# A change to a kernel

A Trainium2 kernel in Tile for eight cores. Each change is traced through the code before it is run; then its result is given, and at the end why.

## The inputs

From the reference program:

~~~python
kernel_name = 'mk_prb_d2_jaxref_r8_97765e'
~~~

The reference program's inputs, by name, type and shape, before any split over the cores:

~~~text
L0_attn_x: bfloat16 [4, 1024, 128]
L0_attn_wq: bfloat16 [128, 128]
L0_attn_aq: bfloat16 [16, 128]
L0_attn_bq: bfloat16 [128, 16]
L0_attn_wk: bfloat16 [128, 128]
L0_attn_ak: bfloat16 [16, 128]
L0_attn_bk: bfloat16 [128, 16]
L0_attn_wv: bfloat16 [128, 128]
L0_attn_av: bfloat16 [16, 128]
L0_attn_bv: bfloat16 [128, 16]
L0_attn_wo: bfloat16 [128, 128]
L0_attn_ao: bfloat16 [16, 128]
L0_attn_bo: bfloat16 [128, 16]
L0_ffn_Wr: bfloat16 [128, 8]
L0_ffn_W1: bfloat16 [8, 128, 512]
L0_ffn_W2: bfloat16 [8, 512, 128]
L0_ffn_W3: bfloat16 [8, 128, 512]
L1_attn_W: bfloat16 [768, 128]
L1_attn_b: bfloat16 [768]
L1_attn_Wd: bfloat16 [128, 256]
L1_ffn_gate_w: bfloat16 [128, 8]
L1_ffn_gate_b: bfloat16 [8]
L1_ffn_w1: bfloat16 [8, 128, 512]
L1_ffn_b1: bfloat16 [8, 512]
L1_ffn_w2: bfloat16 [8, 512, 128]
L1_ffn_b2: bfloat16 [8, 128]
~~~

## The kernel

This version passes the check below.

~~~python
import concourse.bass as bass
from concourse import mybir
from concourse.masks import make_identity
AF = mybir.ActivationFunctionType
ALU = mybir.AluOpType
BF = mybir.dt.bfloat16
F32 = mybir.dt.float32
U32 = mybir.dt.uint32
AX = mybir.AxisListType
ET = mybir.EngineType
GROUPS = [
    [(0, 0, 512)],
    [(1, 0, 448), (7, 448, 64)],
    [(2, 0, 384), (6, 384, 128)],
    [(3, 0, 320), (5, 320, 192)],
    [(4, 0, 256)],
]
def input_shard_spec():
    return {"L0_attn_x": (("core_a", "core_b"), None, None)}
def kernel(tc, ins, outs):
    nc = tc.nc
    V, S, G, T = nc.vector, nc.scalar, nc.gpsimd, nc.tensor
    with tc.sbuf_pool(name="cst", bufs=1) as cst, tc.sbuf_pool(name="wk", bufs=2) as wk:
        _body(tc, nc, V, S, G, T, cst, wk, ins, outs)
def _body(tc, nc, V, S, G, T, cst, wk, ins, outs):
    ins = {k: v[tuple(slice(None) for _ in v.shape)] for k, v in ins.items()}
    pid_sp = nc.sync.partition_id()
    x_all = cst.tile([128, 8, 128], BF, name="x_all")
    nc.sync.dma_start(out=x_all[:], in_=ins["L0_attn_x"].rearrange("b (p c) d -> p (b c) d", p=128))
    x_own = cst.tile([128, 4, 128], BF, name="x_own")
    xo_src = ins["L0_attn_x"].rearrange("b (m h r c) d -> (b h) m r (c d)", h=2, r=16, c=4)
    nc.sync.dma_start(out=x_own[:].rearrange("p c d -> p (c d)"), in_=xo_src[bass.ds(pid_sp % 2, 1)])
    w4 = cst.tile([128, 4, 128], BF, name="w4")
    a4 = cst.tile([16, 4, 128], BF, name="a4")
    b4 = cst.tile([128, 4, 16], BF, name="b4")
    for i, n in enumerate("qkvo"):
        nc.gpsimd.dma_start(out=w4[:, i, :], in_=ins["L0_attn_w" + n])
        nc.gpsimd.dma_start(out=a4[:, i, :], in_=ins["L0_attn_a" + n])
        nc.gpsimd.dma_start(out=b4[:, i, :], in_=ins["L0_attn_b" + n])
    wr_b = cst.tile([128, 2, 8], BF, name="wr_b")
    nc.sync.dma_start(out=wr_b[:, 0, :], in_=ins["L0_ffn_Wr"])
    nc.sync.dma_start(out=wr_b[:, 1, :], in_=ins["L1_ffn_gate_w"])
    W1 = cst.tile([128, 8, 512], BF, name="W1")
    W3 = cst.tile([128, 8, 512], BF, name="W3")
    W2 = cst.tile([128, 8, 4, 128], BF, name="W2")
    U1 = cst.tile([128, 8, 512], BF, name="U1")
    U2 = cst.tile([128, 8, 4, 128], BF, name="U2")
    for e in range(0, 8, 2):
        nc.sync.dma_start(out=W1[:, e:e + 2], in_=ins["L0_ffn_W1"][e:e + 2].rearrange("e d f -> d e f"))
        nc.sync.dma_start(out=W3[:, e:e + 2], in_=ins["L0_ffn_W3"][e:e + 2].rearrange("e d f -> d e f"))
        nc.sync.dma_start(out=W2[:, e:e + 2], in_=ins["L0_ffn_W2"][e:e + 2].rearrange("e (p b) d -> p e b d", b=4))
    wg = cst.tile([128, 6, 128], BF, name="wg")
    nc.sync.dma_start(out=wg[:], in_=ins["L1_attn_W"].rearrange("(k p) d -> p k d", p=128))
    wd = cst.tile([128, 256], BF, name="wd")
    nc.sync.dma_start(out=wd[:], in_=ins["L1_attn_Wd"])
    bg_b = cst.tile([128, 6], BF, name="bg_b")
    nc.sync.dma_start(out=bg_b[:], in_=ins["L1_attn_b"].rearrange("(k p) -> p k", p=128))
    gb_b = cst.tile([1, 8], BF, name="gb_b")
    nc.sync.dma_start(out=gb_b[:], in_=ins["L1_ffn_gate_b"].unsqueeze(0))
    b1_b = cst.tile([128, 8, 4], BF, name="b1_b")
    nc.sync.dma_start(out=b1_b[:], in_=ins["L1_ffn_b1"].rearrange("e (p b) -> p e b", b=4))
    b2_b = cst.tile([8, 128], BF, name="b2_b")
    nc.sync.dma_start(out=b2_b[:], in_=ins["L1_ffn_b2"])
    for e in range(0, 8, 4):
        nc.sync.dma_start(out=U1[:, e:e + 4], in_=ins["L1_ffn_w1"][e:e + 4].rearrange("e d f -> d e f"))
        nc.sync.dma_start(out=U2[:, e:e + 4], in_=ins["L1_ffn_w2"][e:e + 4].rearrange("e (p b) d -> p e b d", b=4))
    id_f = cst.tile([128, 128], F32, name="id_f")
    make_identity(nc, id_f[:])
    id_b = cst.tile([128, 128], BF, name="id_b")
    G.tensor_copy(id_b[:], id_f[:])
    msk2 = cst.tile([128, 2, 64], BF, name="msk2")
    G.memset(msk2[:], 1.0)
    G.affine_select(out=msk2[:], in_=msk2[:], pattern=[[64, 2], [1, 64]], compare_op=ALU.is_ge, fill=0.0, base=0, channel_multiplier=-1)
    kmask = cst.tile([128, 4], F32, name="kmask")
    V.reduce_sum(out=kmask[:], in_=id_f[:].rearrange("p (i j d) -> p j i d", j=4, d=8), axis=AX.XY)
    iota8 = cst.tile([128, 8], F32, name="iota8")
    G.iota(iota8[:], pattern=[[1, 8]], base=0, channel_multiplier=0, allow_small_or_imprecise_dtypes=True)
    vaug = cst.tile([128, 8, 4, 4, 32], BF, name="vaug")
    G.memset(vaug[:], 0.0)
    ones_j = cst.tile([128, 4, 32], BF, name="ones_j")
    G.memset(ones_j[:], 0.0)
    for j in range(4):
        G.memset(ones_j[:, j, 8 * j:8 * j + 8], 1.0)
    ones1 = cst.tile([1, 128], F32, name="ones1")
    G.memset(ones1[:], 1.0)
    pid_v = V.partition_id()
    h_v = pid_v % 2
    msk = cst.tile([128, 1, 64], BF, name="msk")
    V.tensor_copy(msk[:], msk2[:, bass.ds(h_v, 1), :])
    def ln_stats(x, n, name):
        st = wk.tile([128, 8, 6], F32, name="st", tag="st")
        mv = cst.tile([128, n, 2], F32, name=name + "mv")
        for c in range(n):
            V.bn_stats(out=st[:, c, :], in_=x[:, c, :])
        for c in range(n):
            V.bn_aggr(out=mv[:, c, :], in_=st[:, c, :])
        rs = cst.tile([128, n], F32, name=name + "rs")
        V.tensor_scalar(out=rs[:], in0=mv[:, :, 1], scalar1=1e-5, scalar2=None, op0=ALU.add)
        S.activation(rs[:], rs[:], AF.Ln)
        S.activation(rs[:], rs[:], AF.Exp, scale=-0.5)
        return mv, rs
    def ln_apply(out, x, mv, rs, n, engs):
        for c in range(n):
            engs[c % len(engs)].tensor_scalar(out=out[:, c, :], in0=x[:, c, :], scalar1=mv[:, c, 0:1], scalar2=rs[:, c:c + 1], op0=ALU.subtract, op1=ALU.mult)
    def own_xnT(psp, xn, name):
        pt = psp.tile([128, 4, 128], F32, name="pt", tag="m")
        for c in range(4):
            T.transpose(pt[:, c, :], xn[:, c, :], id_f[:])
        o32 = cst.tile([128, 512], F32, name=name + "32")
        o16 = cst.tile([128, 512], BF, name=name + "16")
        V.tensor_copy(o16[:].rearrange("d (p c) -> d c p", c=4), pt[:])
        S.copy(o32[:].rearrange("d (p c) -> d c p", c=4), pt[:])
        return o32, o16
    def router(psp, x32, wr, name, bias=None, eps=False):
        lg = psp.tile([128, 4, 8], F32, name="lg", tag="m")
        for c in range(4):
            T.matmul(lg[:, c, :], lhsT=x32[:, c::4], rhs=wr, start=True, stop=bias is None)
            if bias is not None:
                T.matmul(lg[:, c, :], lhsT=ones1[:], rhs=bias, start=False, stop=True)
        l = cst.tile([128, 4, 8], F32, name=name + "l")
        V.tensor_copy(l[:], lg[:])
        mx = cst.tile([128, 4, 8], F32, name=name + "mx")
        ix = cst.tile([128, 4, 8], U32, name=name + "ix")
        for c in range(4):
            V.max(out=mx[:, c, :], in_=l[:, c, :])
        for c in range(4):
            V.max_index(out=ix[:, c, :], in_max=mx[:, c, :], in_values=l[:, c, :])
        ixf = cst.tile([128, 4, 2], F32, name=name + "ixf")
        V.tensor_copy(ixf[:], ix[:, :, 0:2])
        ex = cst.tile([128, 4, 8], F32, name=name + "ex")
        V.tensor_tensor(out=ex[:], in0=mx[:], in1=mx[:, :, 0:1].broadcast_to([128, 4, 8]), op=ALU.subtract)
        S.activation(ex[:], ex[:], AF.Exp)
        den = cst.tile([128, 4, 1], F32, name=name + "den")
        V.tensor_tensor(out=den[:], in0=ex[:, :, 0:1], in1=ex[:, :, 1:2], op=ALU.add)
        if eps:
            sm = cst.tile([128, 4, 1], F32, name=name + "sm")
            V.reduce_sum(out=sm[:], in_=ex[:], axis=AX.X)
            V.scalar_tensor_tensor(out=den[:], in0=sm[:], scalar=1e-9, in1=den[:], op0=ALU.mult, op1=ALU.add)
        V.reciprocal(den[:], den[:])
        w = cst.tile([128, 4, 2], F32, name=name + "w")
        V.tensor_tensor(out=w[:], in0=ex[:, :, 0:2], in1=den[:].broadcast_to([128, 4, 2]), op=ALU.mult)
        cb = cst.tile([128, 4, 8], F32, name=name + "cb")
        cb2 = cst.tile([128, 4, 8], F32, name=name + "cb2")
        io = iota8[:].unsqueeze(1).broadcast_to([128, 4, 8])
        for k, t in ((0, cb), (1, cb2)):
            V.tensor_tensor(out=t[:], in0=io, in1=ixf[:, :, k:k + 1].broadcast_to([128, 4, 8]), op=ALU.is_equal)
            V.tensor_tensor(out=t[:], in0=t[:], in1=w[:, :, k:k + 1].broadcast_to([128, 4, 8]), op=ALU.mult)
        V.tensor_tensor(out=cb[:], in0=cb[:], in1=cb2[:], op=ALU.add)
        return cb
    acc = cst.tile([128, 4, 128], F32, name="acc")
    with tc.manual_schedule(engines={ET.Activation}):
        S.preload_act_table_set("natural_log_exp_and_others")
        with tc.psum_pool(name="psA", bufs=1) as psA:
            mv, rs = ln_stats(x_own, 4, "o")
            xn = cst.tile([128, 4, 128], F32, name="xn")
            ln_apply(xn, x_own, mv, rs, 4, [V])
            xo32, xo16 = own_xnT(psA, xn, "xo")
            wr = cst.tile([128, 2, 8], F32, name="wr")
            V.tensor_copy(wr[:], wr_b[:])
            cb = router(psA, xo32, wr[:, 0, :], "r0")
            mva, rsa = ln_stats(x_all, 8, "a")
            xna = cst.tile([128, 8, 128], BF, name="xna")
            ln_apply(xna, x_all, mva, rsa, 8, [V, G])
            pta = psA.tile([128, 8, 128], BF, name="pta", tag="m")
            for c in range(8):
                T.transpose(pta[:, c, :], xna[:, c, :], id_b[:])
            xaT = cst.tile([128, 1024], BF, name="xaT")
            V.tensor_copy(xaT[:].rearrange("d (p c) -> d c p", c=8), pta[:])
            bt = psA.tile([16, 4, 128], BF, name="bt", tag="m")
            for i in range(4):
                T.transpose(bt[:, i, :], b4[:, i, :], id_b[:])
            bT = cst.tile([16, 4, 128], BF, name="bT")
            V.tensor_scalar(out=bT[:], in0=bt[:], scalar1=1.0 / 16, scalar2=None, op0=ALU.mult)
            wt = psA.tile([128, 4, 128], F32, name="wt", tag="m")
            for i in range(4):
                T.matmul(wt[:, i, :], lhsT=w4[:, i, :], rhs=id_b[:], start=True, stop=False)
                T.matmul(wt[:, i, :], lhsT=a4[:, i, :], rhs=bT[:, i, :], start=False, stop=True)
            WT = cst.tile([128, 4, 128], BF, name="WT")
            V.tensor_copy(WT[:], wt[:])
            pq = psA.tile([128, 512], F32, name="pq", tag="hg", bufs=5)
            T.matmul(pq[:], lhsT=WT[:, 0, :], rhs=xo16[:], start=True, stop=True)
            QT = cst.tile([128, 512], BF, name="QT")
            V.tensor_copy(QT[:], pq[:])
            KT = cst.tile([128, 1024], BF, name="KT")
            for n in range(2):
                pk = psA.tile([128, 512], F32, name="pk", tag="hg", bufs=5)
                T.matmul(pk[:], lhsT=WT[:, 1, :], rhs=xaT[:, 512 * n:512 * n + 512], start=True, stop=True)
                V.tensor_copy(KT[:, 512 * n:512 * n + 512], pk[:])
            KTm = cst.tile([128, 4, 1024], BF, name="KTm")
            for j in range(4):
                V.tensor_scalar(out=KTm[:, j, :], in0=KT[:], scalar1=kmask[:, j:j + 1], scalar2=None, op0=ALU.mult)
            for n in range(2):
                pv = psA.tile([128, 4, 128], F32, name="pv", tag="hg", bufs=5)
                for k in range(4):
                    kb = 4 * n + k
                    T.matmul(pv[:, k, :], lhsT=xaT[:, 128 * kb:128 * kb + 128], rhs=WT[:, 2, :], start=True, stop=True)
                pvr = pv[:].rearrange("p k (i j d) -> p k i j d", j=4, d=8)
                for j in range(4):
                    V.tensor_copy(vaug[:, 4 * n:4 * n + 4, j, :, 8 * j:8 * j + 8], pvr[:, :, :, j, :])
            for e in range(8):
                y = psA.tile([128, 4, 128], F32, name="y", tag="y", bufs=2)
                for f in range(4):
                    ph = psA.tile([128, 512], F32, name="ph", tag="hg", bufs=5)
                    T.matmul(ph[:], lhsT=W1[:, e, f::4], rhs=xo16[:], start=True, stop=True)
                    pg = psA.tile([128, 512], F32, name="pg", tag="hg", bufs=5)
                    T.matmul(pg[:], lhsT=W3[:, e, f::4], rhs=xo16[:], start=True, stop=True)
                    sl = wk.tile([128, 512], BF, name="sl", tag="sl", bufs=4)
                    S.activation(sl[:], ph[:], AF.Silu)
                    ac = wk.tile([128, 512], BF, name="ac", tag="ac", bufs=4)
                    V.tensor_tensor(out=ac[:], in0=sl[:], in1=pg[:], op=ALU.mult)
                    for c in range(4):
                        T.matmul(y[:, c, :], lhsT=ac[:, c::4], rhs=W2[:, e, f, :], start=f == 0 and c == 0, stop=f == 3 and c == 3, skip_group_check=True)
                for c in range(4):
                    V.scalar_tensor_tensor(out=acc[:, c, :], in0=y[:, c, :], scalar=cb[:, c, e:e + 1], in1=x_own[:, c, :] if e == 0 else acc[:, c, :], op0=ALU.mult, op1=ALU.add)
        with tc.psum_pool(name="psB", bufs=1) as psB:
            ctx = psB.tile([128, 512], F32, name="ctx", tag="ctx")
            den = psB.tile([128, 512], F32, name="den", tag="den")
            for j in range(4):
                for gi, grp in enumerate(GROUPS):
                    wid = grp[-1][1] + grp[-1][2]
                    P = wk.tile([128, 4, 512], BF, name="P", tag="P", bufs=3)
                    for i2 in range(2):
                        sc = psB.tile([128, 2, 512], F32, name="sc", tag="sc", bufs=2)
                        for ii in range(2):
                            i = 2 * i2 + ii
                            for kb, off, n in grp:
                                T.matmul(sc[:, ii, off:off + n], lhsT=KTm[32 * i:32 * i + 32, j, 128 * kb:128 * kb + 128], rhs=QT[32 * i:32 * i + 32, 512 - n:512], start=True, stop=True)
                        S.activation(P[:, 2 * i2:2 * i2 + 2, 0:wid], sc[:, :, 0:wid], AF.Exp, bias=-25.0, scale=1.0 / 8.0 ** 0.5)
                    for kb, off, n in grp:
                        G.tensor_tensor(out=P[:, :, off:off + 64], in0=P[:, :, off:off + 64], in1=msk[:].broadcast_to([128, 4, 64]), op=ALU.mult)
                    first, last = (j == 0 and gi == 0), (j == 3 and gi == 4)
                    for kb, off, n in grp:
                        for i in range(4):
                            T.matmul(ctx[32 * i:32 * i + 32, 512 - n:512], lhsT=vaug[:, kb, j, i, :], rhs=P[:, i, off:off + n], start=first, stop=last, skip_group_check=True)
                        for i in range(4):
                            T.matmul(den[32 * i:32 * i + 32, 512 - n:512], lhsT=ones_j[:, j, :], rhs=P[:, i, off:off + n], start=first, stop=last, skip_group_check=True)
            S.preload_act_table_set("natural_log_exp_and_others")
            rden = cst.tile([128, 512], F32, name="rden")
            V.reciprocal(rden[:], den[:])
            cn = cst.tile([128, 512], BF, name="cn")
            V.tensor_tensor(out=cn[:], in0=rden[:], in1=ctx[:], op=ALU.mult)
            po = psB.tile([128, 4, 128], F32, name="po", tag="m")
            for c in range(4):
                T.matmul(po[:, c, :], lhsT=cn[:, c::4], rhs=WT[:, 3, :], start=True, stop=True)
            x1 = cst.tile([128, 4, 128], F32, name="x1")
            V.tensor_tensor(out=x1[:], in0=acc[:], in1=po[:], op=ALU.add)
        with tc.psum_pool(name="psC", bufs=1) as psC:
            wgp = psC.tile([128, 6, 128], BF, name="wgp", tag="m")
            for k in range(6):
                T.transpose(wgp[:, k, :], wg[:, k, :], id_b[:])
            WgT = cst.tile([128, 6, 128], BF, name="WgT")
            V.tensor_copy(WgT[:], wgp[:])
            wdp = psC.tile([128, 2, 128], BF, name="wdp", tag="m")
            for k in range(2):
                T.transpose(wdp[:, k, :], wd[:, 128 * k:128 * k + 128], id_b[:])
            WdT = cst.tile([128, 2, 128], BF, name="WdT")
            V.tensor_scalar(out=WdT[:], in0=wdp[:], scalar1=0.5, scalar2=None, op0=ALU.mult)
            bgh = cst.tile([128, 6], F32, name="bgh")
            V.tensor_scalar(out=bgh[:], in0=bg_b[:], scalar1=0.5, scalar2=None, op0=ALU.mult)
            bgp = cst.tile([128, 6], F32, name="bgp")
            V.tensor_scalar(out=bgp[:], in0=bg_b[:], scalar1=0.5, scalar2=None, op0=ALU.add)
            gbf = cst.tile([1, 8], F32, name="gbf")
            V.tensor_copy(gbf[:], gb_b[:])
            b1f = cst.tile([128, 8, 4], F32, name="b1f")
            V.tensor_copy(b1f[:], b1_b[:])
            b2f = cst.tile([8, 128], F32, name="b2f")
            V.tensor_copy(b2f[:], b2_b[:])
            mv1, rs1 = ln_stats(x1, 4, "n1")
            xn1 = cst.tile([128, 4, 128], F32, name="xn1")
            ln_apply(xn1, x1, mv1, rs1, 4, [V])
            xp32, xp16 = own_xnT(psC, xn1, "xp")
            cb1 = router(psC, xp32, wr[:, 1, :], "r1", bias=gbf[:], eps=True)
            Ft = cst.tile([128, 2, 512], F32, name="Ft")
            Ut = cst.tile([128, 2, 512], F32, name="Ut")
            for g in range(2):
                zs = []
                for k in range(3):
                    z = psC.tile([128, 512], F32, name="z", tag="hg", bufs=4)
                    T.matmul(z[:], lhsT=WgT[:, 2 * k + g, :], rhs=xp16[:], start=True, stop=True)
                    t = wk.tile([128, 512], F32, name="t", tag="t%d" % k)
                    S.activation(t[:], z[:], AF.Tanh, bias=bgh[:, 2 * k + g:2 * k + g + 1], scale=0.5)
                    zs.append((z, t))
                V.tensor_scalar(out=Ft[:, g, :], in0=zs[0][1][:], scalar1=0.5, scalar2=0.5, op0=ALU.mult, op1=ALU.add)
                sg = wk.tile([128, 512], F32, name="sg", tag="sg")
                V.tensor_scalar(out=sg[:], in0=zs[2][1][:], scalar1=0.5, scalar2=0.5, op0=ALU.mult, op1=ALU.add)
                V.scalar_tensor_tensor(out=sg[:], in0=zs[2][0][:], scalar=bgp[:, 4 + g:5 + g], in1=sg[:], op0=ALU.add, op1=ALU.max)
                V.scalar_tensor_tensor(out=Ut[:, g, :], in0=zs[1][1][:], scalar=1.0, in1=sg[:], op0=ALU.add, op1=ALU.mult)
            Fs = cst.tile([128, 2, 8], F32, name="Fs")
            V.tensor_copy(Fs[:], Ft[:, :, 0::64])
            ex = cst.tile([128, 2, 2, 8], F32, name="ex")
            Fr = Ft[:].rearrange("p g (m r) -> p g m r", r=64)
            for g in range(2):
                V.tensor_reduce(out=ex[:, 1, g, :], in_=Fr[:, g], axis=AX.X, op=ALU.mult)
            V.memset(Ft[:, :, 0::64], 0.0)
            hl = cst.tile([128, 2, 512], F32, name="hl")
            for g in range(2):
                V.tensor_tensor_scan(out=hl[:, g, :], data0=Ft[:, g, :], data1=Ut[:, g, :], initial=0.0, op0=ALU.mult, op1=ALU.add)
            V.tensor_copy(ex[:, 0], hl[:, :, 63::64])
            exg = cst.tile([128, 8, 32], F32, name="exg")
            with tc.collective(replica_groups=[list(range(8))], shared_outs=[exg[:]], sems=1) as cc:
                (recv,) = cc.sems
                cc.remote_dma_broadcast_einops(exg[:], ex[:].rearrange("p a g m -> p (a g m)"), remote_sem=recv, repeat="R p f -> S p R f")
                cc.wait_inc(recv, 16, acquire=[exg[:]])
            seq = cst.tile([128, 2, 2, 8, 2], F32, name="seq")
            pr = exg[:].rearrange("p (b h) f -> p b h f", h=2)[:, bass.ds(pid_v // 2, 1)]
            V.tensor_copy(seq[:].rearrange("p a g m h -> p h (a g m)"), pr.rearrange("p b h f -> p (b h) f"))
            C = cst.tile([128, 2, 17], F32, name="C")
            V.memset(C[:], 1.0)
            for g in range(2):
                V.tensor_tensor_scan(out=C[:, g, 1:17], data0=seq[:, 1, g].rearrange("p m h -> p (m h)"), data1=seq[:, 0, g].rearrange("p m h -> p (m h)"), initial=1.0, op0=ALU.mult, op1=ALU.add)
            car = cst.tile([128, 2, 8], F32, name="car")
            V.tensor_tensor(out=car[:].unsqueeze(3), in0=C[:, :, 0:16].rearrange("p g (m h) -> p g m h", h=2)[:, :, :, bass.ds(h_v, 1)], in1=Fs[:].unsqueeze(3), op=ALU.mult)
            V.tensor_tensor(out=Ut[:, :, 0::64], in0=Ut[:, :, 0::64], in1=car[:], op=ALU.add)
            hb = cst.tile([128, 2, 512], BF, name="hb")
            for g in range(2):
                V.tensor_tensor_scan(out=hb[:, g, :], data0=Ft[:, g, :], data1=Ut[:, g, :], initial=0.0, op0=ALU.mult, op1=ALU.add)
            for e in range(8):
                y = psC.tile([128, 4, 128], F32, name="y", tag="y", bufs=2)
                for f in range(4):
                    ph = psC.tile([128, 512], F32, name="ph", tag="hg", bufs=4)
                    T.matmul(ph[:], lhsT=U1[:, e, f::4], rhs=xp16[:], start=True, stop=True)
                    ac = wk.tile([128, 512], BF, name="ac", tag="ac", bufs=4)
                    S.activation(ac[:], ph[:], AF.Gelu, bias=b1f[:, e, f:f + 1])
                    for c in range(4):
                        T.matmul(y[:, c, :], lhsT=ac[:, c::4], rhs=U2[:, e, f, :], start=f == 0 and c == 0, stop=f == 3 and c == 3, skip_group_check=True)
                for c in range(4):
                    V.scalar_tensor_tensor(out=x1[:, c, :], in0=y[:, c, :], scalar=cb1[:, c, e:e + 1], in1=x1[:, c, :], op0=ALU.mult, op1=ALU.add)
            cbp = psC.tile([8, 4, 128], F32, name="cbp", tag="m")
            for c in range(4):
                T.transpose(cbp[:, c, :], cb1[:, c, :], id_f[:])
            cbT = cst.tile([8, 4, 128], F32, name="cbT")
            V.tensor_copy(cbT[:], cbp[:])
            pz = psC.tile([128, 4, 128], F32, name="pz", tag="z")
            for c in range(4):
                T.matmul(pz[:, c, :], lhsT=cbT[:, c, :], rhs=b2f[:], start=True, stop=False)
                for g in range(2):
                    T.matmul(pz[:, c, :], lhsT=hb[:, g, c::4], rhs=WdT[:, g, :], start=False, stop=g == 1)
            ob = cst.tile([128, 512], BF, name="ob")
            V.tensor_tensor(out=ob[:], in0=x1[:].rearrange("p c d -> p (c d)"), in1=pz[:].rearrange("p c d -> p (c d)"), op=ALU.add)
            og = cst.tile([128, 8, 512], BF, name="og")
            with tc.collective(replica_groups=[list(range(8))], shared_outs=[og[:]], sems=1) as cc:
                (recv,) = cc.sems
                cc.remote_dma_broadcast_einops(og[:], ob[:], remote_sem=recv, repeat="R p f -> S p R f")
                cc.wait_inc(recv, 16, acquire=[og[:]])
            ov = outs[0].rearrange("b (m h r c) d -> b h m r (c d)", h=2, r=16, c=4)
            for b in range(4):
                for h in range(2):
                    [nc.sync, nc.scalar][h].dma_start(out=ov[b, h], in_=og[:, 2 * b + h, :])
~~~

## The check

Each version is built for the chip and then run in the instruction-level simulator with its race detector on. The run must end, and the outputs must be finite and agree with the reference within bounds. A version can fail by a data race, a semaphore race, a deadlock, NaN or inf, wrong values, a read of memory that it has not written, or a refusal by the build. The simulator fills memory that was never written with NaN and refuses most reads of bytes that still belong to an earlier tile. Tile gives a tile its slot at its first write; tiles of one tag take their slots in the order in which the code first writes them, while other ready work may be reordered; a deadlock over slots is found when the kernel is built.

## Change 1, to the kernel above

~~~diff
--- before.py
+++ after.py
@@ -26,18 +26,18 @@
     ins = {k: v[tuple(slice(None) for _ in v.shape)] for k, v in ins.items()}
     pid_sp = nc.sync.partition_id()
     x_all = cst.tile([128, 8, 128], BF, name="x_all")
-    nc.sync.dma_start(out=x_all[:], in_=ins["L0_attn_x"].rearrange("b (p c) d -> p (b c) d", p=128))
     x_own = cst.tile([128, 4, 128], BF, name="x_own")
-    xo_src = ins["L0_attn_x"].rearrange("b (m h r c) d -> (b h) m r (c d)", h=2, r=16, c=4)
-    nc.sync.dma_start(out=x_own[:].rearrange("p c d -> p (c d)"), in_=xo_src[bass.ds(pid_sp % 2, 1)])
     w4 = cst.tile([128, 4, 128], BF, name="w4")
     a4 = cst.tile([16, 4, 128], BF, name="a4")
     b4 = cst.tile([128, 4, 16], BF, name="b4")
-    for i, n in enumerate("qkvo"):
-        nc.gpsimd.dma_start(out=w4[:, i, :], in_=ins["L0_attn_w" + n])
+    wr_b = cst.tile([128, 2, 8], BF, name="wr_b")
+    nc.scalar.dma_start(out=x_all[:], in_=ins["L0_attn_x"].rearrange("b (p c) d -> p (b c) d", p=128))
+    xo_src = ins["L0_attn_x"].rearrange("b (m h r c) d -> (b h) m r (c d)", h=2, r=16, c=4)
+    nc.sync.dma_start(out=x_own[:].rearrange("p c d -> p (c d)"), in_=xo_src[bass.ds(pid_sp % 2, 1)])
+    for i, n in enumerate("kqvo"):
+        nc.gpsimd.dma_start(out=b4[:, i, :], in_=ins["L0_attn_b" + n])
+        nc.sync.dma_start(out=w4[:, i, :], in_=ins["L0_attn_w" + n])
         nc.gpsimd.dma_start(out=a4[:, i, :], in_=ins["L0_attn_a" + n])
-        nc.gpsimd.dma_start(out=b4[:, i, :], in_=ins["L0_attn_b" + n])
-    wr_b = cst.tile([128, 2, 8], BF, name="wr_b")
     nc.sync.dma_start(out=wr_b[:, 0, :], in_=ins["L0_ffn_Wr"])
     nc.sync.dma_start(out=wr_b[:, 1, :], in_=ins["L1_ffn_gate_w"])
     W1 = cst.tile([128, 8, 512], BF, name="W1")
@@ -53,14 +53,14 @@
     nc.sync.dma_start(out=wg[:], in_=ins["L1_attn_W"].rearrange("(k p) d -> p k d", p=128))
     wd = cst.tile([128, 256], BF, name="wd")
     nc.sync.dma_start(out=wd[:], in_=ins["L1_attn_Wd"])
+    gb_b = cst.tile([1, 8], BF, name="gb_b")
+    nc.sync.dma_start(out=gb_b[:], in_=ins["L1_ffn_gate_b"].unsqueeze(0))
+    b2_b = cst.tile([8, 128], BF, name="b2_b")
+    nc.sync.dma_start(out=b2_b[:], in_=ins["L1_ffn_b2"])
     bg_b = cst.tile([128, 6], BF, name="bg_b")
     nc.sync.dma_start(out=bg_b[:], in_=ins["L1_attn_b"].rearrange("(k p) -> p k", p=128))
-    gb_b = cst.tile([1, 8], BF, name="gb_b")
-    nc.sync.dma_start(out=gb_b[:], in_=ins["L1_ffn_gate_b"].unsqueeze(0))
     b1_b = cst.tile([128, 8, 4], BF, name="b1_b")
     nc.sync.dma_start(out=b1_b[:], in_=ins["L1_ffn_b1"].rearrange("e (p b) -> p e b", b=4))
-    b2_b = cst.tile([8, 128], BF, name="b2_b")
-    nc.sync.dma_start(out=b2_b[:], in_=ins["L1_ffn_b2"])
     for e in range(0, 8, 4):
         nc.sync.dma_start(out=U1[:, e:e + 4], in_=ins["L1_ffn_w1"][e:e + 4].rearrange("e d f -> d e f"))
         nc.sync.dma_start(out=U2[:, e:e + 4], in_=ins["L1_ffn_w2"][e:e + 4].rearrange("e (p b) d -> p e b d", b=4))
@@ -68,6 +68,10 @@
     make_identity(nc, id_f[:])
     id_b = cst.tile([128, 128], BF, name="id_b")
     G.tensor_copy(id_b[:], id_f[:])
+    perm = cst.tile([128, 2, 128], BF, name="perm")
+    G.memset(perm[:], 0.0)
+    for k in range(2):
+        G.tensor_copy(perm[:, k, :].rearrange("p (i jj r) -> p i jj r", jj=2, r=16)[:, :, :, 0:8], id_b[:].rearrange("p (i k jj d) -> p k i jj d", k=2, jj=2, d=8)[:, k])
     msk2 = cst.tile([128, 2, 64], BF, name="msk2")
     G.memset(msk2[:], 1.0)
     G.affine_select(out=msk2[:], in_=msk2[:], pattern=[[64, 2], [1, 64]], compare_op=ALU.is_ge, fill=0.0, base=0, channel_multiplier=-1)
@@ -77,10 +81,9 @@
     G.iota(iota8[:], pattern=[[1, 8]], base=0, channel_multiplier=0, allow_small_or_imprecise_dtypes=True)
     vaug = cst.tile([128, 8, 4, 4, 32], BF, name="vaug")
     G.memset(vaug[:], 0.0)
-    ones_j = cst.tile([128, 4, 32], BF, name="ones_j")
-    G.memset(ones_j[:], 0.0)
     for j in range(4):
-        G.memset(ones_j[:, j, 8 * j:8 * j + 8], 1.0)
+        o = 16 * (j % 2) + 8
+        G.memset(vaug[:, :, j, :, o:o + 8], 1.0)
     ones1 = cst.tile([1, 128], F32, name="ones1")
     G.memset(ones1[:], 1.0)
     pid_v = V.partition_id()
@@ -111,8 +114,9 @@
         V.tensor_copy(o16[:].rearrange("d (p c) -> d c p", c=4), pt[:])
         S.copy(o32[:].rearrange("d (p c) -> d c p", c=4), pt[:])
         return o32, o16
-    def router(psp, x32, wr, name, bias=None, eps=False):
-        lg = psp.tile([128, 4, 8], F32, name="lg", tag="m")
+    def router(psp, x32, wr, name, bias=None, eps=False, use_tanh=False, lg=None):
+        if lg is None:
+            lg = psp.tile([128, 4, 8], F32, name="lg", tag="m")
         for c in range(4):
             T.matmul(lg[:, c, :], lhsT=x32[:, c::4], rhs=wr, start=True, stop=bias is None)
             if bias is not None:
@@ -129,7 +133,14 @@
         V.tensor_copy(ixf[:], ix[:, :, 0:2])
         ex = cst.tile([128, 4, 8], F32, name=name + "ex")
         V.tensor_tensor(out=ex[:], in0=mx[:], in1=mx[:, :, 0:1].broadcast_to([128, 4, 8]), op=ALU.subtract)
-        S.activation(ex[:], ex[:], AF.Exp)
+        if use_tanh:
+            S.activation(ex[:], ex[:], AF.Tanh, scale=0.5)
+            om = cst.tile([128, 4, 8], F32, name=name + "om")
+            V.tensor_scalar(out=om[:], in0=ex[:], scalar1=-1.0, scalar2=1.0, op0=ALU.mult, op1=ALU.add)
+            V.reciprocal(om[:], om[:])
+            V.scalar_tensor_tensor(out=ex[:], in0=ex[:], scalar=1.0, in1=om[:], op0=ALU.add, op1=ALU.mult)
+        else:
+            S.activation(ex[:], ex[:], AF.Exp)
         den = cst.tile([128, 4, 1], F32, name=name + "den")
         V.tensor_tensor(out=den[:], in0=ex[:, :, 0:1], in1=ex[:, :, 1:2], op=ALU.add)
         if eps:
@@ -147,103 +158,196 @@
             V.tensor_tensor(out=t[:], in0=t[:], in1=w[:, :, k:k + 1].broadcast_to([128, 4, 8]), op=ALU.mult)
         V.tensor_tensor(out=cb[:], in0=cb[:], in1=cb2[:], op=ALU.add)
         return cb
-    acc = cst.tile([128, 4, 128], F32, name="acc")
-    with tc.manual_schedule(engines={ET.Activation}):
+    cbd = nc.dram_tensor("cbd", [8, 512], F32)
+    with tc.manual_schedule(engines={ET.Activation, ET.PE}):
         S.preload_act_table_set("natural_log_exp_and_others")
-        with tc.psum_pool(name="psA", bufs=1) as psA:
+        with tc.psum_pool(name="psB", bufs=1) as psB:
+            def bank(name, shape=(128, 512), dt=F32):
+                return psB.tile(list(shape), dt, name=name, tag="hg", bufs=3)
+            mva, rsa = ln_stats(x_all, 8, "a")
+            xna = cst.tile([128, 8, 128], BF, name="xna")
+            ln_apply(xna, x_all, mva, rsa, 8, [V, V, G])
             mv, rs = ln_stats(x_own, 4, "o")
             xn = cst.tile([128, 4, 128], F32, name="xn")
-            ln_apply(xn, x_own, mv, rs, 4, [V])
-            xo32, xo16 = own_xnT(psA, xn, "xo")
-            wr = cst.tile([128, 2, 8], F32, name="wr")
-            V.tensor_copy(wr[:], wr_b[:])
-            cb = router(psA, xo32, wr[:, 0, :], "r0")
-            mva, rsa = ln_stats(x_all, 8, "a")
-            xna = cst.tile([128, 8, 128], BF, name="xna")
-            ln_apply(xna, x_all, mva, rsa, 8, [V, G])
-            pta = psA.tile([128, 8, 128], BF, name="pta", tag="m")
-            for c in range(8):
-                T.transpose(pta[:, c, :], xna[:, c, :], id_b[:])
-            xaT = cst.tile([128, 1024], BF, name="xaT")
-            V.tensor_copy(xaT[:].rearrange("d (p c) -> d c p", c=8), pta[:])
-            bt = psA.tile([16, 4, 128], BF, name="bt", tag="m")
+            ln_apply(xn, x_own, mv, rs, 4, [V, G])
+            S.preload_act_table_set("exp_and_others")
+            bt = bank("bt", (16, 4, 128), BF)
             for i in range(4):
                 T.transpose(bt[:, i, :], b4[:, i, :], id_b[:])
             bT = cst.tile([16, 4, 128], BF, name="bT")
             V.tensor_scalar(out=bT[:], in0=bt[:], scalar1=1.0 / 16, scalar2=None, op0=ALU.mult)
-            wt = psA.tile([128, 4, 128], F32, name="wt", tag="m")
+            wt = bank("wt", (128, 4, 128))
             for i in range(4):
                 T.matmul(wt[:, i, :], lhsT=w4[:, i, :], rhs=id_b[:], start=True, stop=False)
                 T.matmul(wt[:, i, :], lhsT=a4[:, i, :], rhs=bT[:, i, :], start=False, stop=True)
             WT = cst.tile([128, 4, 128], BF, name="WT")
-            V.tensor_copy(WT[:], wt[:])
-            pq = psA.tile([128, 512], F32, name="pq", tag="hg", bufs=5)
-            T.matmul(pq[:], lhsT=WT[:, 0, :], rhs=xo16[:], start=True, stop=True)
+            S.copy(WT[:], wt[:])
+            pta = bank("pta", (128, 8, 128), BF)
+            for c in range(8):
+                T.transpose(pta[:, c, :], xna[:, c, :], id_b[:])
+            xaT = cst.tile([128, 1024], BF, name="xaT")
+            xaTr = xaT[:].rearrange("d (p c) -> d c p", c=8)
+            V.tensor_copy(xaTr[:, 0:4], pta[:, 0:4])
+            S.copy(xaTr[:, 4:8], pta[:, 4:8])
+            pt = bank("pt", (128, 4, 128))
+            for c in range(4):
+                T.transpose(pt[:, c, :], xn[:, c, :], id_f[:])
+            xo32 = cst.tile([128, 512], F32, name="xo32")
+            xo16 = cst.tile([128, 512], BF, name="xo16")
+            V.tensor_copy(xo16[:].rearrange("d (p c) -> d c p", c=4), pt[:])
+            S.copy(xo32[:].rearrange("d (p c) -> d c p", c=4), pt[:])
+            KT = cst.tile([128, 1024], BF, name="KT")
+            KTm = cst.tile([128, 4, 1024], BF, name="KTm")
+            for n in range(2):
+                pk = bank("pk")
+                T.matmul(pk[:], lhsT=WT[:, 0, :], rhs=xaT[:, 512 * n:512 * n + 512], start=True, stop=True)
+                V.tensor_copy(KT[:, 512 * n:512 * n + 512], pk[:])
+                V.tensor_scalar(out=KTm[:, 0, 512 * n:512 * n + 512], in0=KT[:, 512 * n:512 * n + 512], scalar1=kmask[:, 0:1], scalar2=None, op0=ALU.mult)
+            pq = bank("pq")
+            T.matmul(pq[:], lhsT=WT[:, 1, :], rhs=xo16[:], start=True, stop=True)
             QT = cst.tile([128, 512], BF, name="QT")
-            V.tensor_copy(QT[:], pq[:])
-            KT = cst.tile([128, 1024], BF, name="KT")
+            S.copy(QT[:], pq[:])
             for n in range(2):
-                pk = psA.tile([128, 512], F32, name="pk", tag="hg", bufs=5)
-                T.matmul(pk[:], lhsT=WT[:, 1, :], rhs=xaT[:, 512 * n:512 * n + 512], start=True, stop=True)
-                V.tensor_copy(KT[:, 512 * n:512 * n + 512], pk[:])
-            KTm = cst.tile([128, 4, 1024], BF, name="KTm")
-            for j in range(4):
-                V.tensor_scalar(out=KTm[:, j, :], in0=KT[:], scalar1=kmask[:, j:j + 1], scalar2=None, op0=ALU.mult)
-            for n in range(2):
-                pv = psA.tile([128, 4, 128], F32, name="pv", tag="hg", bufs=5)
+                pv = bank("pv", (128, 4, 128))
                 for k in range(4):
                     kb = 4 * n + k
                     T.matmul(pv[:, k, :], lhsT=xaT[:, 128 * kb:128 * kb + 128], rhs=WT[:, 2, :], start=True, stop=True)
                 pvr = pv[:].rearrange("p k (i j d) -> p k i j d", j=4, d=8)
                 for j in range(4):
-                    V.tensor_copy(vaug[:, 4 * n:4 * n + 4, j, :, 8 * j:8 * j + 8], pvr[:, :, :, j, :])
-            for e in range(8):
-                y = psA.tile([128, 4, 128], F32, name="y", tag="y", bufs=2)
-                for f in range(4):
-                    ph = psA.tile([128, 512], F32, name="ph", tag="hg", bufs=5)
-                    T.matmul(ph[:], lhsT=W1[:, e, f::4], rhs=xo16[:], start=True, stop=True)
-                    pg = psA.tile([128, 512], F32, name="pg", tag="hg", bufs=5)
-                    T.matmul(pg[:], lhsT=W3[:, e, f::4], rhs=xo16[:], start=True, stop=True)
-                    sl = wk.tile([128, 512], BF, name="sl", tag="sl", bufs=4)
-                    S.activation(sl[:], ph[:], AF.Silu)
-                    ac = wk.tile([128, 512], BF, name="ac", tag="ac", bufs=4)
-                    V.tensor_tensor(out=ac[:], in0=sl[:], in1=pg[:], op=ALU.mult)
+                    o = 16 * (j % 2)
+                    V.tensor_copy(vaug[:, 4 * n:4 * n + 4, j, :, o:o + 8], pvr[:, :, :, j, :])
+            for j in range(1, 4):
+                V.tensor_scalar(out=KTm[:, j, :], in0=KT[:], scalar1=kmask[:, j:j + 1], scalar2=None, op0=ALU.mult)
+            wr = cst.tile([128, 2, 8], F32, name="wr")
+            V.tensor_copy(wr[:], wr_b[:])
+            y = psB.tile([128, 4, 128], F32, name="y", tag="y")
+            units = [(j, gi, i) for j in range(4) for gi in range(5) for i in range(4)]
+            sct, Pt, ctxs = {}, {}, {}
+            def score(u):
+                j, gi, i = units[u]
+                sc = psB.tile([128, 512], F32, name="sc", tag="sc", bufs=3)
+                for kb, off, n in GROUPS[gi]:
+                    T.matmul(sc[:, off:off + n], lhsT=KTm[32 * i:32 * i + 32, j, 128 * kb:128 * kb + 128], rhs=QT[32 * i:32 * i + 32, 512 - n:512], start=True, stop=True)
+                sct[u] = sc
+            def expo(u):
+                j, gi, i = units[u]
+                if i == 0:
+                    Pt[(j, gi)] = wk.tile([128, 4, 512], BF, name="P", tag="P", bufs=5)
+                P = Pt[(j, gi)]
+                wid = GROUPS[gi][-1][1] + GROUPS[gi][-1][2]
+                S.activation(P[:, i, 0:wid], sct.pop(u)[:, 0:wid], AF.Exp, bias=-25.0, scale=1.0 / 8.0 ** 0.5)
+                if i == 3:
+                    for kb, off, n in GROUPS[gi]:
+                        G.tensor_tensor(out=P[:, :, off:off + 64], in0=P[:, :, off:off + 64], in1=msk[:].broadcast_to([128, 4, 64]), op=ALU.mult)
+            cds = []
+            def pv_group(q):
+                j, gi = divmod(q, 5)
+                P = Pt.pop((j, gi))
+                if j % 2 == 0 and gi == 0:
+                    ctxs[j // 2] = psB.tile([128, 512], F32, name="ctx", tag="ctx")
+                ctx = ctxs[j // 2]
+                first, last = (j % 2 == 0 and gi == 0), (j % 2 == 1 and gi == 4)
+                for kb, off, n in GROUPS[gi]:
+                    for i in range(4):
+                        T.matmul(ctx[32 * i:32 * i + 32, 512 - n:512], lhsT=vaug[:, kb, j, i, :], rhs=P[:, i, off:off + n], start=first, stop=last, skip_group_check=True)
+                if last:
+                    cd = cst.tile([128, 512], F32, name="cd%d" % (j // 2))
+                    V.tensor_copy(cd[:], ctx[:])
+                    cds.append(cd)
+            hts, acs, xcs = {}, {}, {}
+            def xc(e):
+                cB = wk.tile([128, 512], F32, name="cB", tag="cB", bufs=8)
+                nc.sync.dma_start(out=cB[:], in_=cbd[e:e + 1, :].partition_broadcast(128).rearrange("p o l -> p (o l)"))
+                xcs[e] = cst.tile([128, 512], BF, name="xc%d" % e)
+                G.tensor_tensor(out=xcs[e][:], in0=xo32[:], in1=cB[:], op=ALU.mult)
+            def ffn_hg(b):
+                e, f = divmod(b, 4)
+                ph = bank("ph")
+                T.matmul(ph[:], lhsT=W1[:, e, f::4], rhs=xo16[:], start=True, stop=True)
+                pg = bank("pg")
+                T.matmul(pg[:], lhsT=W3[:, e, f::4], rhs=xcs[e][:], start=True, stop=True)
+                hts[b] = (ph, pg)
+            def ffn_act(b):
+                ph, pg = hts.pop(b)
+                t = wk.tile([128, 512], F32, name="t", tag="tt", bufs=3)
+                S.activation(t[:], ph[:], AF.Tanh, scale=0.5)
+                u = wk.tile([128, 512], F32, name="u", tag="uu", bufs=2)
+                V.scalar_tensor_tensor(out=u[:], in0=t[:], scalar=1.0, in1=ph[:], op0=ALU.add, op1=ALU.mult)
+                ac = wk.tile([128, 512], BF, name="ac", tag="ac", bufs=5)
+                V.tensor_tensor(out=ac[:], in0=u[:], in1=pg[:], op=ALU.mult)
+                acs[b] = ac
+            def ffn_y(b):
+                e, f = divmod(b, 4)
+                ac = acs.pop(b)
+                for c in range(4):
+                    T.matmul(y[:, c, :], lhsT=ac[:, c::4], rhs=W2[:, e, f, :], start=b == 0 and c == 0, stop=False, skip_group_check=True)
+            NU, START, LA = len(units), 16, 2
+            for u in range(LA):
+                score(u)
+            lgt = psB.tile([128, 4, 8], F32, name="lgt", tag="hg", bufs=3)
+            cb = router(psB, xo32, wr[:, 0, :], "r0", lg=lgt)
+            cbT_p = bank("cbT_p", (8, 4, 128))
+            pvq, nb, ny = 0, 0, 0
+            for u in range(NU):
+                if u + LA < NU:
+                    score(u + LA)
+                if u == 6:
                     for c in range(4):
-                        T.matmul(y[:, c, :], lhsT=ac[:, c::4], rhs=W2[:, e, f, :], start=f == 0 and c == 0, stop=f == 3 and c == 3, skip_group_check=True)
+                        T.transpose(cbT_p[:, c, :], cb[:, c, :], id_f[:])
+                    cbT0 = cst.tile([8, 512], F32, name="cbT0")
+                    V.tensor_scalar(out=cbT0[:].rearrange("e (p c) -> e c p", c=4), in0=cbT_p[:], scalar1=0.5, scalar2=None, op0=ALU.mult)
+                    nc.sync.dma_start(out=cbd[:, :], in_=cbT0[:])
+                    for e in range(8):
+                        xc(e)
+                expo(u)
+                if u >= START and (u - START) % 2 == 0 and nb < 32:
+                    ffn_hg(nb)
+                    if nb >= 1:
+                        ffn_act(nb - 1)
+                    nb += 1
+                    if nb >= 4:
+                        ffn_y(ny)
+                        ny += 1
+                if u % 4 == 3 and u >= 11:
+                    pv_group(pvq)
+                    pvq += 1
+            while nb < 32:
+                ffn_hg(nb)
+                ffn_act(nb - 1)
+                nb += 1
+            ffn_act(31)
+            while pvq < 20:
+                pv_group(pvq)
+                pvq += 1
+            cns = []
+            for k in range(2):
+                dt_ = bank("dt_", (128, 4, 8))
                 for c in range(4):
-                    V.scalar_tensor_tensor(out=acc[:, c, :], in0=y[:, c, :], scalar=cb[:, c, e:e + 1], in1=x_own[:, c, :] if e == 0 else acc[:, c, :], op0=ALU.mult, op1=ALU.add)
-        with tc.psum_pool(name="psB", bufs=1) as psB:
-            ctx = psB.tile([128, 512], F32, name="ctx", tag="ctx")
-            den = psB.tile([128, 512], F32, name="den", tag="den")
-            for j in range(4):
-                for gi, grp in enumerate(GROUPS):
-                    wid = grp[-1][1] + grp[-1][2]
-                    P = wk.tile([128, 4, 512], BF, name="P", tag="P", bufs=3)
-                    for i2 in range(2):
-                        sc = psB.tile([128, 2, 512], F32, name="sc", tag="sc", bufs=2)
-                        for ii in range(2):
-                            i = 2 * i2 + ii
-                            for kb, off, n in grp:
-                                T.matmul(sc[:, ii, off:off + n], lhsT=KTm[32 * i:32 * i + 32, j, 128 * kb:128 * kb + 128], rhs=QT[32 * i:32 * i + 32, 512 - n:512], start=True, stop=True)
-                        S.activation(P[:, 2 * i2:2 * i2 + 2, 0:wid], sc[:, :, 0:wid], AF.Exp, bias=-25.0, scale=1.0 / 8.0 ** 0.5)
-                    for kb, off, n in grp:
-                        G.tensor_tensor(out=P[:, :, off:off + 64], in0=P[:, :, off:off + 64], in1=msk[:].broadcast_to([128, 4, 64]), op=ALU.mult)
-                    first, last = (j == 0 and gi == 0), (j == 3 and gi == 4)
-                    for kb, off, n in grp:
-                        for i in range(4):
-                            T.matmul(ctx[32 * i:32 * i + 32, 512 - n:512], lhsT=vaug[:, kb, j, i, :], rhs=P[:, i, off:off + n], start=first, stop=last, skip_group_check=True)
-                        for i in range(4):
-                            T.matmul(den[32 * i:32 * i + 32, 512 - n:512], lhsT=ones_j[:, j, :], rhs=P[:, i, off:off + n], start=first, stop=last, skip_group_check=True)
+                    T.matmul(dt_[:, c, :], lhsT=cds[k][:, 128 * c:128 * c + 128], rhs=id_f[:, 8::16], start=True, stop=True)
+                rd = cst.tile([128, 4, 8], F32, name="rd%d" % k)
+                V.reciprocal(rd[:], dt_[:])
+                rdx = cst.tile([128, 4, 8, 16], F32, name="rdx%d" % k)
+                V.tensor_copy(rdx[:], rd[:].unsqueeze(3).broadcast_to([128, 4, 8, 16]))
+                rb = bank("rb")
+                for c in range(4):
+                    T.matmul(rb[:, 128 * c:128 * c + 128], lhsT=rdx[:, c].rearrange("p a r -> p (a r)"), rhs=id_f[:], start=True, stop=True)
+                cn = cst.tile([128, 512], BF, name="cn%d" % k)
+                V.tensor_tensor(out=cn[:], in0=cds[k][:], in1=rb[:], op=ALU.mult)
+                cns.append(cn)
+            wop = bank("wop", (128, 2, 128))
+            for k in range(2):
+                T.matmul(wop[:, k, :], lhsT=perm[:, k, :], rhs=WT[:, 3, :], start=True, stop=True)
+            Wo = cst.tile([128, 2, 128], BF, name="Wo")
+            S.copy(Wo[:], wop[:])
+            while ny < 32:
+                ffn_y(ny)
+                ny += 1
+            for k in range(2):
+                for c in range(4):
+                    T.matmul(y[:, c, :], lhsT=cns[k][:, c::4], rhs=Wo[:, k, :], start=False, stop=k == 1 and c == 3, skip_group_check=True)
             S.preload_act_table_set("natural_log_exp_and_others")
-            rden = cst.tile([128, 512], F32, name="rden")
-            V.reciprocal(rden[:], den[:])
-            cn = cst.tile([128, 512], BF, name="cn")
-            V.tensor_tensor(out=cn[:], in0=rden[:], in1=ctx[:], op=ALU.mult)
-            po = psB.tile([128, 4, 128], F32, name="po", tag="m")
-            for c in range(4):
-                T.matmul(po[:, c, :], lhsT=cn[:, c::4], rhs=WT[:, 3, :], start=True, stop=True)
             x1 = cst.tile([128, 4, 128], F32, name="x1")
-            V.tensor_tensor(out=x1[:], in0=acc[:], in1=po[:], op=ALU.add)
+            V.tensor_tensor(out=x1[:], in0=x_own[:], in1=y[:], op=ALU.add)
         with tc.psum_pool(name="psC", bufs=1) as psC:
             wgp = psC.tile([128, 6, 128], BF, name="wgp", tag="m")
             for k in range(6):
@@ -269,7 +373,8 @@
             xn1 = cst.tile([128, 4, 128], F32, name="xn1")
             ln_apply(xn1, x1, mv1, rs1, 4, [V])
             xp32, xp16 = own_xnT(psC, xn1, "xp")
-            cb1 = router(psC, xp32, wr[:, 1, :], "r1", bias=gbf[:], eps=True)
+            S.preload_act_table_set("gelu_and_others")
+            cb1 = router(psC, xp32, wr[:, 1, :], "r1", bias=gbf[:], eps=True, use_tanh=True)
             Ft = cst.tile([128, 2, 512], F32, name="Ft")
             Ut = cst.tile([128, 2, 512], F32, name="Ut")
             for g in range(2):
~~~

### Trace

1. Hunks in order.
   - Loads: `x_all` moves to `nc.scalar`, `w4` to `nc.sync`. The loop string becomes `"kqvo"`. Bias loads are reordered.
   - Constants: `perm` [128,2,128] is new, `ones_j` is gone, ones go into `vaug`.
   - `router` gains `use_tanh` and `lg`.
   - DRAM tensor `cbd` [8,512] is new. `manual_schedule` now covers `ET.PE`.
   - `psA` and the old `psB` merge into one `psB` with tags `hg` (3), `y`, `sc` (3), `ctx`. Attention and FFN are interleaved; `acc` and `den` go.
   - `psC`: `gelu_and_others` is preloaded and router r1 uses tanh.

2. Loads. With `"kqvo"`, index 0 is k and 1 is q for `w4`, `a4` and `b4` alike. `pk` uses `WT[:, 0, :]`, `pq` uses `WT[:, 1, :]`, v stays 2 and o stays 3. Does `w4` on `nc.sync` become an illegal casting DMA? The Trainium skill's DMA page ties casts to GpSimd. The inputs list gives the dtype of `L0_attn_w*` as bfloat16, and every other weight and x already goes to BF tiles over `nc.sync`, so it is no cast.

3. `perm` and `vaug`. `perm[p,k,32i+16jj+d]` copies identity column 32i+16k+8jj+d, which is head dimension 32i+8j+d for j=2k+jj. Columns r≥8 stay 0 from the memset. `vaug` for j=3: values at 16..24, ones at 24..32, zeros below. For j=2: values at 0..8, ones at 8..16. Two j thus share one `ctx` bank without overlap. All operands are SBUF, legal for GpSimd.

4. PSUM space: `hg` 3 + `y` 1 + `sc` 3 + `ctx` 1 = 8 banks. `pta` is 8*128*2 = 2048 bytes, one bank. It fits exactly.

5. Setup on PE in order: bt, wt, pta, pt, pk, pk, pq, pv, pv rotate over three `hg` slots. Each is evicted by Vector or ACT copies that need only earlier matmuls. ACT order is Ln/Exp, Ln/Exp, WT, half of xaT, xo32, QT; none needs a later PE instruction. `xaTr[:, 0:4]` and `[4:8]` cover all eight c before `pk`. Are two engines reading one bank (`pta`, `pt`) a collision? Tile serializes same-bank accesses of two engines within a tensor, which closes it.

6. Scores. `score(0)`, `score(1)`, then the router; at u=0 `score(2)`, at u=1 `score(3)`, which reuses slot 0 after `expo(0)`, already emitted. Last: `score(79)` at u=77. Each unit writes its own bank, so different row tiles meet in one bank only across a released slot. Within a unit, two `start=True` matmuls take disjoint columns and nothing accumulates there.

7. P slots. Group q is allocated at u=4q and consumed by `pv_group(q)` at u=4q+11, the first at 11. About three are live of five. At u=79 pvq becomes 18, and groups 18 and 19 follow the loop. G masks each P after i=3, before its `pv_group`.

8. `ctx`. For q=0 and q=10 every quadrant gets `start=True` over 512 columns; later groups accumulate. `ctx` has one slot: q=10 waits for `cd0`, copied after q=9. That copy is emitted earlier and depends on nothing later.

9. `hg` in the FFN. u=16: ph0, pg0. u=18: ph1 takes the third slot, pg1 waits for ph0, whose readers are in `ffn_act(0)`, emitted after `ffn_hg(1)`. Is this a slot cycle? The Tanh on ACT stands behind `expo(18)`, whose scores were issued at u=16; the Vector read follows it. Neither needs pg1. If the manual order is per engine, no cycle. u=20: ph2 needs pg0 freed by the multiply for 0, pg2 needs ph1 freed by `ffn_act(1)`, behind `expo(20)`, scores issued at u=18. The pattern repeats to b=31 at u=78. `ac`: at `ffn_act(b)` the y matmuls up to b-3 are already emitted, so five slots suffice.

10. Tail: nb=32, ny=29. `ffn_act(31)`, pv 18 and 19, then dt_, rb twice, wop, then y 29..31. The waiting `ac` are 29, 30, 31. No slot needs anything emitted later.

11. Router coefficients. `cbT_p` is written at u=6, after `lgt` in tag order and before ph0. `cbT0` is [8,512] in token order 4p+c, matching `xo32`. `dma_start(out=cbd[:, :], in_=cbT0[:])` is followed by eight reads of `cbd[e:e+1, :]` on the same queue. The Trainium skill's DMA page says one queue does not order a later read after an earlier write. Only a tracked dependency on `cbd` would put a wait there. `cbd` comes from `nc.dram_tensor`, not a DRAM pool; Tile's stated role is to generate all semaphores from accesses, but the printed lines do not show whether that includes this tensor. The residual risk is a DRAM race.

12. FFN arithmetic: u=(tanh(h/2)+1)*h = 2·silu(h); pg holds 0.5·cb·W3x; the product is cb·silu·g. `y` starts only at b=0, c=0; that start clears the bank's bits, so c=1..3 overwrite on first touch and later matmuls add. Attention joins the same bank, and stop comes at k=1, c=3. Each Vector instruction has at most one PSUM input.

13. Normalization. `id_f[:, 8::16]` picks rows 16a+8, the denominators of a=2i+jj. `rdx` repeats each 16 times and `rb` transposes it back to row 16a+r. `cn` rows r≥8 are den/den, finite, and meet zero rows of `Wo`. Causal self terms keep den positive, so no inf arises.

14. Router r1: t=tanh(x/2) with x≤0, (1+t)/(1-t)=exp(x), divisor in [1,2]. `om` is written before use. Sound.

15. `psC` with PE in order: `z` uses four `hg` slots, with z0 freed by its Tanh. Each y matmul follows its own `ac`; only stalls result. Banks: m 1, hg 4, y 2, z 1 = 8. However, `ac` in `psC` still says `bufs=4` for the same `wk` tag that says `bufs=5` in `ffn_act`. Either count has enough slots: with four, `ac` b waits for y of b-4, emitted before it. Whether the builder accepts differing counts is not shown.

16. SBUF. The largest additions are `cB` 16384, `P` +8192, `xc` 8192 and the tt/uu tiles 10240 bytes per partition. `acc`, `ones_j`, `rden` and `sl` leave. With weights near 41 KiB the total stays well below the 208 KiB limit.

17. Weighing: no certain fault was found. The riskiest new access is the read of `cbd` after its write, closed only by Tile's tracking of `out=cbd[:, :]`; second is the 5-versus-4 `bufs` of `ac`. Slots, values and banks all close, so the forecast is a pass with moderate confidence.

Verdict before the run: it passes the check (chance of passing: 66 in 100).

### Result

The version was refused by the build.

~~~text
   AssertionError: In a pool, same tags must have the same bufs, align_bytes and offset, but bufs 4 != 5 or align_bytes 32 != 32 or offset None != None for ac
~~~

## Trying a fix

Step 15 found this. The message's 5 is the count for `ac` in `ffn_act`, and its 4 belongs to the unchanged Gelu loop in `psC`; both use pool `wk`. Raising the latter to 5 keeps the change's depth. No other shared tag disagrees within its pool.

~~~diff
--- before.py
+++ after.py
@@ -425,5 +425,5 @@
                     ph = psC.tile([128, 512], F32, name="ph", tag="hg", bufs=4)
                     T.matmul(ph[:], lhsT=U1[:, e, f::4], rhs=xp16[:], start=True, stop=True)
-                    ac = wk.tile([128, 512], BF, name="ac", tag="ac", bufs=4)
+                    ac = wk.tile([128, 512], BF, name="ac", tag="ac", bufs=5)
                     S.activation(ac[:], ph[:], AF.Gelu, bias=b1f[:, e, f:f + 1])
                     for c in range(4):
~~~

Both `ac` tiles now agree, and a fifth slot only relaxes the Gelu loop. Counted from the printed tiles, SBUF takes about 211,600 of about 212,800 bytes per partition, far tighter than step 16 allowed. That narrow margin and the DRAM write and reads of `cbd`, which the refused build never tested, are the remaining risks; slots and values close. Chance of passing: 70 in 100.

The patched version passed the check.

The pass confirms that the `ac` counts were the build's objection, that SBUF fits, and that `cbd` raises no fault in the check; it does not prove the byte total or any hunk alone, and the patched version was not run on a chip. The patch cures the fault for the check and gives up nothing of the change. Lowering the count in `ffn_act` to 4 would also make the two agree. The byte count given before the run was slightly high: with each tile padded to 32 bytes per partition, the printed tiles sum to about 211,300 bytes, not 211,600, which leaves about 1,500.

## Why change 1 failed

The message itself states the rule: in one pool, requests under one tag must agree in `bufs`, `align_bytes` and `offset`. `wk` is opened once in `kernel` and serves both FFNs, so the later phase does not start a fresh tag. Before the change both FFNs asked for `ac` with the same count, which protected the untouched line.

On a chip. The build refuses this version, so no program exists and nothing reaches a chip.

The trace in hindsight. Step 15 quoted the fault, then closed on "Either count has enough slots" and left acceptance open; step 17 ranked the pair second and forecast a pass. Whether the slots suffice was the wrong question: a tag has one set of slots in its pool, so two counts cannot both describe it. The printed code keeps other repeated tags consistent: all `hg` in `psB` say 3, including `lgt`, and all `hg` in `psC` say 4.

Step 2 says "every other weight and x already goes to BF tiles over `nc.sync`", but `a4` and `b4` are loaded over `nc.gpsimd` before and after the change. Its conclusion stands: the patched version keeps `w4` on `nc.sync` and passes.

Step 16 says that the total "stays well below the 208 KiB limit". A count of the printed tiles gives about 211,300 of about 212,800 bytes per partition: it fits, but narrowly. Step 11's doubt about `cbd` did not materialise in the check, since the patched version keeps those lines.

To carry over. When a change edits `bufs`, `align_bytes` or `offset` on a tile, or adds a tile under a tag already in use, find every other `tile()` with that tag in the same pool, in later phases the diff does not touch too, and check that the values are equal; a `bufs` count that is merely sufficient is not enough.
